# A change to a kernel

A Trainium2 kernel in raw Bass. Each change is traced through the code before it is run; then its result is given, and at the end why.

## The inputs

From the reference program:

~~~python
kernel_name = 'mk_perceiver_d1_seqx_r4_8ad4e3'
~~~

The reference program's inputs, by name, type and shape:

~~~text
x: float32 [16, 64, 512]
ctx_512: float32 [16, 1024, 128]
L0_xattn_Wq: float32 [2048, 512]
L0_xattn_w_kc_q: float32 [16, 128, 384]
L0_xattn_w_kc_kv: float32 [16, 128, 128]
L0_xattn_W_qr: float32 [16, 384, 64]
L0_xattn_W_kr: float32 [16, 128, 64]
L0_xattn_Wo: float32 [512, 2048]
L0_attn_w_qkv: float32 [2560, 512]
L0_attn_w_o: float32 [512, 2048]
L0_ffn_gate_weight: float32 [16, 512]
L0_ffn_expert_bias: float32 [16]
L0_ffn_gate_proj: float32 [16, 256, 512]
L0_ffn_up_proj: float32 [16, 256, 512]
L0_ffn_down_proj: float32 [16, 512, 256]
L0_ffn_shared_gate: float32 [256, 512]
L0_ffn_shared_up: float32 [256, 512]
L0_ffn_shared_down: float32 [512, 256]
~~~

## The kernel

This version passes the check below. Parts that the changes do not touch are left out, as marked.

~~~python
from contextlib import ExitStack
import numpy as np
import concourse.bass as bass
from concourse import mybir
F32 = mybir.dt.float32
F32R = mybir.dt.float32r
ALU = mybir.AluOpType
ACT = mybir.ActivationFunctionType
AX = mybir.AxisListType
P = 128
B, S, D = 16, 64, 512
T = B * S
NT = T // P
KC = D // P
EPS = 1e-5
BANK = 512
L, DC, H, R, CQ = 1024, 128, 16, 64, 384
# ... lines 18 to 22 left out
W_A = W_KQ + W_QR + W_Q
W_B = W_KR + W_KV + W_O
HQ, HKV, DH = 32, 4, 64
REP = HQ // HKV
# ... lines 27 to 32 left out
WCH = 5
# ... lines 34 to 41 left out
NE, TOPK, NG, TOPG, I = 16, 4, 4, 2, 256
GS = NE // NG
SCALING = 2.5
NIT = I // P
# ... lines 46 to 62 left out
def f32(ap):
    return ap.bitcast(F32)
# ... lines 65 to 68 left out
def rope_kv(pool, keep, b, j):
# ... lines 70 to 76 left out
    for half in range(2):
        dst = kt.rearrange("p (l h a two) -> p l h a two", h=2, a=quarter, two=2)[:, :, half]
        src = kv.rearrange("p (l h a two) -> p l h a two", h=2, a=quarter, two=2)[:, :, 1 - half]
# ... lines 80 to 84 left out
def build_queries(nc, ctx, sem, t, keep):
    x_d, w_pairs, qe_d = t["x"], t["w_pairs"], t["qe"]
    ident, F, h1T, eps_pow = keep["ident"], keep["F"], keep["h1T"], keep["eps_pow"]
    def sb(name, shape, dt=F32):
        return ctx.enter_context(nc.sbuf_tensor(name, shape, dt))
    XP = 4
    T_AT, C_AT = 4, 6
    raw = [sb(f"wraw{j}", [P, W_A + W_B]) for j in range(2)]
# ... lines 93 to 108 left out
    psT = ctx.enter_context(nc.psum_tensor("psT", [P, BANK], F32))
# ... lines 110 to 135 left out
    def _(sp):
        for a in range(XP):
            part = slice(a * NT // XP, (a + 1) * NT // XP)
            sp.dma_start(x_all[:, part, :], x_d[part].rearrange("t p c -> p t c")).then_inc(x_in[a], 16)
        for j in range(2):
            sp.dma_start(raw[j][:], w_pairs[j]).then_inc(w_in[j], 16)
        sp.dma_start(keep["rope_tab"], t["rope_x"]).then_inc(keep["tab_in"], 16)
        sp.dma_start(keep["kv_raw"], t["ctx"][0]).then_inc(keep["kv_in"], 16)
        sp.sem_inc(stage_out, 32)
        def step(p, j, more):
            if more:
                sp.wait_ge(c_mm, p + 1)
                sp.wait_ge(wB_ready, p + 1)
                sp.dma_start(raw[j][:], w_pairs[p + 2]).then_inc(w_in[j], 16)
# ... lines 150 to 167 left out
    def _(pool):
# ... lines 169 to 176 left out
        def split_low(j, q):
            pool.wait_ge(wB_hi, q + 1)
            pool.tensor_tensor(WB[j].lo, raw[j][:, W_A:], f32(WB[j].hi), ALU.subtract).then_inc(wB_ready, 1)
        pool.sem_inc(keep["rope_done"], 1)
# ... lines 181 to 193 left out
    def _(act):
        def split_high(j, n):
            act.wait_ge(w_in[j], 16 * n)
            act.copy(WB[j].hi, raw[j][:, W_A:]).then_inc(wB_hi, 1)
# ... lines 198 to 246 left out
    def _(dve):
        dve.sem_inc(e_free, 2)
        dve.sem_inc(f_free, 2)
# ... lines 250 to 256 left out
        def norm(tt):
            if tt >= 2:
                dve.wait_ge(h1_turned, tt - 1)
            dve.tensor_scalar(h[tt % 2][:], x_all[:, tt, :], mv[:, tt, 0:1], rstd[:, tt:tt + 1],
                              ALU.subtract, ALU.mult).then_inc(h1_made, 1)
        def fold_c(q):
            dve.wait_ge(c_hi, q + 1)
            dve.tensor_tensor(C.lo[:].rearrange("p k m -> p (k m)"), psC[:],
                              f32(C.hi[:].rearrange("p k m -> p (k m)")), ALU.subtract).then_inc(c_ready, 1)
# ... lines 266 to 268 left out
        for tt in range(NT):
            dve.wait_ge(h1_hi, tt + 1)
            dst = slice(tt * P, (tt + 1) * P)
            dve.tensor_tensor(h1T.lo[:, :, dst], (psE if tt % 2 else psQ)[:, 0, :].rearrange("p (k t) -> p k t", k=KC),
                              f32(h1T.hi[:, :, dst]), ALU.subtract).then_inc(h1_lo, 1)
# ... lines 274 to 277 left out
        def key_low(q):
# ... lines 279 to 281 left out
            dve.tensor_tensor(dst.lo[:, cols], psK[q % 2][:], f32(dst.hi[:, cols]),
                              ALU.subtract).then_inc(turned_free, 1)
        def step(p, ahead):
            for half in range(2):
                cols = slice(half * BANK, (half + 1) * BANK)
                dve.wait_ge(q_hi, 2 * p + half + 1)
                dve.tensor_tensor(Q.lo[:, cols], psQ[:, half], f32(Q.hi[:, cols]),
                                  ALU.subtract).then_inc(q_ready, 1)
# ... lines 290 to 292 left out
            for jj in range(2):
                for half in range(2):
                    bs = slice(half * B // 2, (half + 1) * B // 2)
                    dve.wait_ge(e_hi, 4 * p + 2 * jj + half + 1)
                    dve.tensor_tensor(stage_w[:, 1, bs, jj, :], psE[:, half].rearrange("p (b s) -> p b s", s=S),
                                      f32(stage_w[:, 0, bs, jj, :]), ALU.subtract).then_inc(e_free, 1)
# ... lines 299 to 302 left out
            for jj in range(2):
                dve.wait_ge(f_hi, 2 * p + jj + 1)
                dst = bass.ds(2 * p + jj, 1)
                dve.tensor_tensor(F.lo[:, dst, :], psF[:, jj:jj + 1], f32(F.hi[:, dst, :]),
                                  ALU.subtract).then_inc(f_free, 1)
# ... lines 308 to 313 left out
    def _(pe):
# ... lines 315 to 350 left out
        def step(p, j, ahead, n):
# ... lines 352 to 375 left out
            for jj in range(2):
                pe.wait_ge(f_free, 2 * p + jj + 1)
                kv, wo = W_KR + jj * DC, W_KR + W_KV + jj * D
                mm3(pe, psF[:, jj], WB[j].at(ALL, slice(kv, kv + DC)), WB[j].at(ALL, slice(wo, wo + D)),
# ... lines 380 to 394 left out
def turn_order(c, has_k):
    out = []
    for k in range(LT):
        out.append(("P", k))
        if c >= 2 and has_k and k in K_STEPS:
            out.append(("K", K_STEPS.index(k)))
        if k == R_STEP:
            out.append(("R", 0))
    return out
def turn_counts(has_k):
    at, split = {}, 0
    for c in range(HB):
        for what in turn_order(c, has_k):
            at[(c, *what)] = (len(at), split)
            split += what[0] != "R"
# ... lines 410 to 415 stand in the diff
    qe_d = t["qe"].rearrange("a b d p x -> b d a (p x)")
    def sb(name, shape, dt=F32):
        return ctx.enter_context(nc.sbuf_tensor(name, shape, dt))
# ... lines 419 to 428 left out
    XT, X1, HN = sb("x_tile", [P, D]), sb("x1_tile", [P, D]), sb("h2_tile", [P, D])
    H2 = sb("h2T_tile", [P, 2, D])
# ... lines 431 to 434 left out
    psS = [ctx.enter_context(nc.psum_tensor(f"psS{j}", [P, L], F32)) for j in range(2)]
    psT = [ctx.enter_context(nc.psum_tensor(f"psTr{j}", [P, BANK], F32)) for j in range(2)]
    psV = ctx.enter_context(nc.psum_tensor("psV", [P, BANK], F32))
    psX = ctx.enter_context(nc.psum_tensor("psX", [P, BANK], F32))
# ... lines 439 to 450 left out
    AT = {True: turn_counts(True), False: turn_counts(False)}
# ... lines 452 to 463 left out
    w_in, w_hi, w_ready = keep["wqkv_in"], keep["wqkv_hi"], keep["wqkv_ready"]
    block = ctx.enter_context(nc.Block())
    @block.sync
    def _(sp):
        for done in keep["cleared"]:
            sp.sem_clear(done)
# ... lines 470 to 474 left out
        def fill(r):
            sp.dma_start(t["xs_r"][r], t["zeros"]).then_inc(keep["fill_in"], 16)
        sp.wait_ge(stage_out, 32 * (NP + 1))
# ... lines 478 to 485 stand in the diff
                if not last:
                    sp.wait_ge(s_mm, RT * (HB * i + 3 + j))
                    load_qe(2 * i + 2 + j, j)
# ... lines 489 to 496 stand in the diff
        sp.wait_ge(turned, place(NT - 2, 2, "K", 1, True)[0])
        sp.wait_ge(kv_lo, B - 1)
# ... lines 499 to 503 left out
        for j in range(2):
            sp.wait_ge(w_ready, j + 1)
            sp.dma_start(keep["early"][j], t["w_qkv"][2 + j]).then_inc(w_in[2 + j], 16)
    @block.gpsimd
    def _(pool):
        pool.sem_inc(ct_lo, 1)
        def kv_low(b, j):
            pool.wait_ge(kv_hi, b + 1)
            pool.tensor_tensor(KV[j].lo.rearrange("p l d -> p (l d)"), kr[j],
                               f32(KV[j].hi.rearrange("p l d -> p (l d)")), ALU.subtract).then_inc(kv_lo, 1)
        def ctx_low(n, c):
            cols = (slice((c // 2) * H // 2, (c // 2 + 1) * H // 2), slice((c % 2) * S, (c % 2 + 1) * S))
            pool.wait_ge(ct_hi, n + 1)
            pool.tensor_tensor(CT.lo[:, cols[0], cols[1]], CX[:].rearrange("p (h s) -> p h s", s=S),
                               f32(CT.hi[:, cols[0], cols[1]]), ALU.subtract).then_inc(ct_lo, 1)
# ... lines 519 to 522 left out
        def iteration(i, first, last):
            for c in range(HB):
                n, j, hf, has_k, more = halves(i, c, last)
                if c == 3 and not first:
                    root(i - 1)
                if not (first and c == 0):
# ... lines 529 to 533 left out
                if c < 2 and not last:
                    if first:
# ... lines 536 to 544 left out
    def _(act):
        act.sem_inc(exp_done, 2)
        act.sem_inc(x1_out, 16)
        act.sem_inc(h2_out, 16)
# ... lines 549 to 575 left out
        def turned_k(slot, j, q, count):
            act.wait_ge(turned, count)
            act.copy(KT[j].hi[:, q * BANK:(q + 1) * BANK], psT[slot][:]).then_inc(turned_hi, 1)
# ... lines 579 to 581 left out
        def iteration(i, first, last):
            for c in range(HB):
                n, j, hf, has_k, more = halves(i, c, last)
                for k in range(LT):
                    g = place(i, c, "P", k, has_k)
                    slot = AT[has_k][(c, "P", k)][0] % 2
                    act.wait_ge(turned, g[0])
                    wait(act, pv_done, LT * n + k - PTN + 1 if k >= PTN else LT * n - LT + (LT - 2, LT - 1, LT - 3)[k] + 1)
                    act.copy(PT[k % PTN].hi[:], psT[slot][:]).then_inc(turned_hi, 1)
# ... lines 591 to 599 left out
                    if k == R_STEP:
                        g = place(i, c, "R", 0, has_k)
                        slot = AT[has_k][(c, "R", 0)][0] % 2
                        act.wait_ge(turned, g[0])
                        act.copy(RB[:], psT[slot][:]).then_inc(rows_made, 1)
# ... lines 605 to 621 left out
    def _(dve):
        dve.sem_inc(turned_free, 2)
        dve.sem_inc(cx_done, 1)
        dve.sem_inc(x1_made, 1)
        dve.sem_inc(h2_lo, 1)
# ... lines 627 to 630 left out
        def lo_part(hi_count, out, slot, hi):
            dve.wait_ge(turned_hi, hi_count)
            dve.tensor_tensor(out, psT[slot][:], f32(hi), ALU.subtract).then_inc(turned_free, 1)
# ... lines 634 to 641 left out
        def aggregate(tt):
            dve.wait_ge(ln2, 3 * tt + 1)
            dve.sem_inc(ln2_seen, 1)
# ... lines 645 to 648 left out
        def norm(tt):
            dve.wait_ge(rstd2, tt + 1)
            dve.tensor_scalar(HN[:], X1[:], mv[:, 0:1], rstd[:], ALU.subtract, ALU.mult).then_inc(h2_made, 1)
        def h2_low(tt):
            dve.wait_ge(h2_hi, tt + 1)
            dve.tensor_tensor(H2[:, 1, :].bitcast(F32R), psX[:], H2[:, 0, :], ALU.subtract).then_inc(h2_lo, 1)
        LN_STEPS = {(2, 4): residual, (2, 5): stats, (2, 6): aggregate, (2, 7): variance, (3, 0): norm}
        def wqkv_low(c):
            dve.wait_ge(w_hi, c + 1)
            dve.tensor_tensor(W[c].lo, keep["early"][c], f32(W[c].hi), ALU.subtract).then_inc(w_ready, 1)
# ... lines 659 to 690 left out
        for part in LN_STEPS.values():
# ... lines 692 to 694 left out
    def _(pe):
# ... lines 696 to 703 left out
        def turn(slot, src):
            for q in range(BANK // P):
                last = pe.transpose(psT[slot][:, q * P:(q + 1) * P], src(q), ident[:])
            last.then_inc(turned, 1)
        def turn_k(slot, j, at):
            turn(slot, lambda q: kr[j][:, (4 * at + q) * P:(4 * at + q + 1) * P])
# ... lines 710 to 741 left out
        def iteration(i, first, last):
            for c in range(HB):
                n, j, hf, has_k, more = halves(i, c, last)
                for k in range(LT):
# ... lines 746 to 748 left out
                    if k % 2 == 0 and more:
                        if k == 0 and c == 0:
                            pe.wait_ge(turned_free, FIRST + 2 if first else place(i - 1, 3, "K", 1, True)[2])
# ... lines 752 to 756 left out
                    if c >= 2 and has_k and k in K_STEPS:
                        q = K_STEPS.index(k)
# ... lines 759 to 764 left out
                    heads = HEADS_AT[c].get(k, ()) if c == 3 or not first else ()
# ... lines 766 to 774 left out
                    if not first and (c, k) == TURN_H2_AT:
# ... lines 776 to 778 left out
        tiles(pe, iteration)
        project(NT - 1, range(H // 4, H))
        turn_h2(NT - 1)
# ... lines 782 to 788 stand in the diff
        return ctx.enter_context(nc.sbuf_tensor(name, shape, dt))
    ws = keep["ws"]
    W = [Shared(ws, c * WSZ, (KC, BANK)) for c in range(WCH)]
# ... lines 792 to 798 stand in the diff
    mask_f, mask = sb("mask_f", [P, BANK]), ws[:, AT_CONST:AT_CONST + BANK]
    ident_r = ws[:, AT_CONST + BANK:AT_CONST + BANK + P]
    HT = [shaped(ws[:, AT_KV + j * HTZ:AT_KV + (j + 1) * HTZ], (2, KC, P)) for j in range(2)]
    QR = sb("q_terms", [P, 2, BANK])
    KR = sb("k_terms", [P, 2, HKV * DH])
    QN, KN = sb("q_rope", [P, BANK]), sb("k_rope", [P, HKV * DH])
    QB = [sb(f"qT{j}", [P, REP, 2, S]) for j in range(2)]
    KB = [sb(f"kTs{j}", [P, HKV, S]) for j in range(2)]
    VB = [Shared(ws, AT_VB + j * VBZ, (2, HKV, 2, DH)) for j in range(2)]
# ... lines 808 to 813 left out
    psS = [ctx.enter_context(nc.psum_tensor(f"psSs{j}", [P, REP, S], F32)) for j in range(2)]
    psP = ctx.enter_context(nc.psum_tensor("psP", [P, REP // 2, P], F32))
    psQ = ctx.enter_context(nc.psum_tensor("psQs", [P, BANK], F32))
    psK = ctx.enter_context(nc.psum_tensor("psK", [P, BANK], F32))
    psT, psTk = (ctx.enter_context(nc.psum_tensor(n, [P, BANK], F32)) for n in ("psTq", "psTk"))
    psO = ctx.enter_context(nc.psum_tensor("psO", [P, BANK], F32))
    w_in = keep["wqkv_in"]
    tab_in = sem("tabs_in")
    ht_in, w_hi, w_ready = keep["ht_in"], keep["wqkv_hi"], keep["wqkv_ready"]
# ... lines 823 to 831 left out
    ao_out = keep["ao_out"]
    def order_k(tt):
        return (HKV + 1) * tt
    def order_q(tt, g):
        return (HKV + 1) * tt + g + 1
    def halves(ap):
        return ap.rearrange("p (h two x) -> p h two x", two=2, x=DH // 2)
    def plan(i, v, last):
# ... lines 840 to 845 stand in the diff
        with eng.Fori(1, NT // 2 - 1) as i:
            for v in range(GI):
                step(i, v, False)
        for v in range(GI):
            step(NT // 2 - 1, v, True)
    block = ctx.enter_context(nc.Block())
    @block.sync
    def _(sp):
# ... lines 854 to 865 stand in the diff
                    sp.wait_ge(ao_out[j], 16 * HKV)
                for j in range(2):
                    sp.dma_start(keep["early"][j].rearrange("p k c -> p (k c)"),
                                 t["ao"][j].rearrange("p h x -> p (h x)")).then_inc(keep["a_in"][j], 16)
            if g == 1 and ahead(GI):
                sp.wait_ge(q_mm, u + 3)
                if isinstance(u, int) and u == 1:
                    sp.wait_ge(keep["h2_out"], 16 * NT + 16)
                sp.dma_start(f32(HT[v // HKV]).rearrange("p a k x -> p a (k x)"),
# ... lines 875 to 883 stand in the diff
                         AO[j][:].rearrange("p (a x) -> p a x", x=P)).then_inc(ao_out[j], 16)
        turns(sp, step)
        store(NGRP - 1, NT - 1, HKV - 1, 1)
    @block.gpsimd
    def _(pool):
# ... lines 889 to 910 left out
        def step(i, v, last):
            u, tt, g, ahead = plan(i, v, last)
            if ahead(3):
# ... lines 914 to 927 stand in the diff
            pool.wait_ge(wo_in[c], 16)
            pool.tensor_copy(WO[c].hi, wo_raw[c]).then_inc(wo_hi, 1)
        turns(pool, step)
    @block.scalar
    def _(act):
        def high(c):
            act.wait_ge(w_in[c], 16)
            act.copy(W[c].hi, raw[c]).then_inc(w_hi, 1)
        def turned(order, dst, n):
            act.wait_ge(t_mm, order + 1)
            src = (psT if n == REP else psTk)[:, 0:n * DH].rearrange("p (h b s) -> p h b s", b=2, s=S)
            for a in range(2):
                for b in range(2):
                    rows = slice(b * DH, (b + 1) * DH)
                    to = dst[rows, a:n:2, b, :] if n == REP else dst[rows, a:n:2, :]
                    act.copy(to, src[a * DH:(a + 1) * DH, :, b, :]).then_inc(t_out, 1)
# ... lines 944 to 948 left out
        def v_high(tt, dst):
            act.wait_ge(k_terms, 3 * tt + 3)
            wait(act, pv_mm, HKV * (tt - 1))
            for b in range(2):
                v = psK[b * S:(b + 1) * S, HKV * DH:].rearrange("p (g x) -> p g x", x=DH)
                for a in range(2):
                    act.copy(dst.hi[a * S:(a + 1) * S, b, :, a, :], v).then_inc(v_hi, 1)
        def attn_out(u, i, v):
            act.wait_ge(pv_mm, u + 1)
            wait(act, ao_out[v % 2], 16 * (GI // 2 * i + v // 2))
# ... lines 959 to 967 left out
        turned(order_k(0), KB[0], HKV)
# ... lines 969 to 971 left out
        def step(i, v, last):
            u, tt, g, ahead = plan(i, v, last)
            if g == 1 and ahead(3):
                v_high(tt + 1, VB[1 - v // HKV])
            if ahead(2):
                if g == 2:
                    turned(order_k(tt + 1), KB[1 - v // HKV], HKV)
                turned(order_q(tt + (g + 2) // HKV, (g + 2) % HKV), QB[v % 2], REP)
# ... lines 980 to 984 left out
            if isinstance(u, int) and u == 1:
                act.wait_ge(keep["h2_out"], 16 * NT + 16)
            if not (isinstance(u, int) and u == 0):
# ... lines 988 to 991 left out
    def _(dve):
        def terms(src, dst, rows, scaled, made):
            x, cs, sn = halves(src), halves(dst[:, 0]), halves(dst[:, 1])
# ... lines 995 to 1001 left out
        def terms_k(tt):
            dve.wait_ge(kv_mm, tt + 1)
            wait(dve, k_roped, tt)
            terms(psK[:, 0:HKV * DH], KR, HKV, 1, k_terms)
        def terms_q(u, src=psQ[:]):
# ... lines 1007 to 1009 left out
        def low(c):
            dve.wait_ge(w_hi, c + 1)
            dve.tensor_tensor(W[c].lo, raw[c], f32(W[c].hi), ALU.subtract).then_inc(w_ready, 1)
# ... lines 1013 to 1018 left out
        def v_low(tt, dst):
            dve.wait_ge(v_hi, 4 * tt + 4)
            for b in range(2):
                v = psK[b * S:(b + 1) * S, HKV * DH:].rearrange("p (g x) -> p g x", x=DH)
                for a in range(2):
                    rows = slice(a * S, (a + 1) * S)
                    dve.tensor_tensor(dst.lo[rows, b, :, a, :], v, f32(dst.hi[rows, b, :, a, :]),
                                      ALU.subtract).then_inc(v_lo, 1)
# ... lines 1027 to 1038 left out
        def step(i, v, last):
# ... lines 1040 to 1047 left out
            dve.tensor_tensor(PT[v % 2].lo[:], psP[:], f32(PT[v % 2].hi[:]), ALU.subtract).then_inc(p_lo, 1)
            if last and v - 2 in WO_SPLIT:
                c = WO_SPLIT.index(v - 2)
                dve.wait_ge(wo_hi, c + 1)
                dve.tensor_tensor(WO[c].lo, wo_raw[c], f32(WO[c].hi), ALU.subtract).then_inc(wo_lo, 1)
# ... lines 1053 to 1056 left out
            if last and v == GI - 1:
                dve.wait_ge(wo_hi, HQ // 2 // KC + 1)
                dve.tensor_tensor(AS.lo, a_first, f32(AS.hi), ALU.subtract).then_inc(wo_lo, 1)
        turns(dve, step)
    @block.tensor
    def _(pe):
        def product(tt, j, n, c, out, made):
            pe.wait_ge(w_ready, c + 1)
# ... lines 1065 to 1076 left out
        def turn(dst, src, n, made, count, before):
            pe.wait_ge(made, count)
            wait(pe, t_out, before)
            for q in range(n // 2):
                last = pe.transpose(dst[:, q * P:(q + 1) * P], src[:, q * P:(q + 1) * P], ident[:])
            last.then_inc(t_mm, 1)
        def turn_k(tt):
            turn(psTk, KN, HKV, k_roped, tt + 1, 4 * order_k(tt - 1) + 4)
# ... lines 1085 to 1102 left out
        def values(u, tt, g, j, v_of):
# ... lines 1104 to 1106 left out
            for b in range(2):
                tokens = slice(b * S, (b + 1) * S)
                v = tuple(part[:, b, g].rearrange("p a d -> p (a d)") for part in (v_of.hi, v_of.lo))
# ... lines 1110 to 1122 left out
        def step(i, v, last):
            u, tt, g, ahead = plan(i, v, last)
            g1, kt1 = (g + 1) % HKV, (v + 1) // HKV % 2
            t3, g3 = tt + (g + 3) // HKV, (g + 3) % HKV
            j3, n3 = (v + 3) // HKV % 2, i + 1 + (v + 3) // GI
            if ahead(3):
# ... lines 1129 to 1131 left out
                pe.wait_ge(w_ready, g3 + 2)
                pe.wait_ge(ht_in[j3], 16 * n3)
            for k in range(KC):
# ... lines 1135 to 1139 left out
                if ahead(1) and k == 0:
                    scores_mask(u + 1, tt + (g + 1) // HKV, g1, (v + 1) % 2)
                if ahead(1):
                    scores(g1, (v + 1) % 2, kt1, range(2 * k, 2 * k + 2))
            if ahead(2):
                if g == 2:
                    turn_k(tt + 1)
                turn_q(u + 2, tt + (g + 2) // HKV, (g + 2) % HKV)
            turn_probs(u, v % 2)
            if not (isinstance(u, int) and u == 0):
                values(u - 1, tt if g else tt - 1, (g - 1) % HKV, (v - 1) % 2, VB[(v - 1) // HKV % 2])
        turns(pe, step)
        values(NGRP - 1, NT - 1, HKV - 1, 1, VB[1])
SLOT = 2 * (2 * KC * I + NIT * D)
NSLOT = 5
# ... lines 1155 to 1164 stand in the diff
C_CNT = C_E + NE
C_STEP = C_CNT + NT
C_REAL = C_STEP + NE
C_END = C_REAL + NE
def _route_rows(bias):
    tri = (np.arange(NE)[None, :] < np.arange(NE)[:, None]).astype(np.float32)
    tri_g = (np.arange(NG)[None, :] < np.arange(NG)[:, None]).astype(np.float32)
    slot = np.arange(NE) % NSLOT
    step = np.where(np.arange(NE) == NE - 1, 0, np.where(slot == NSLOT - 1, 1 - NSLOT, 1)) * SLOT
# ... lines 1174 to 1177 left out
def build_moe(nc, ctx, sem, t, keep):
    ident, eps_pow = keep["ident"], keep["eps_pow"]
    a_in, fill_in = keep["a_in"], keep["fill_in"]
    nh = HQ // 2
    hh = nh // 2
    gu = 2 * KC * I
    wcol = gu + NIT * D
    def sb(name, shape, dt=F32):
        return ctx.enter_context(nc.sbuf_tensor(name, shape, dt))
    early, ahead = keep["early_all"], keep["ahead_all"]
    acc = sb("acc", [P, NT, D])
# ... lines 1189 to 1194 left out
    HN = sb("h3_rows", [P, HR, D])
# ... lines 1196 to 1230 left out
    pb = [ctx.enter_context(nc.psum_tensor(f"bank{j}", [P, BANK], F32)) for j in range(8)]
# ... lines 1232 to 1234 left out
    WO = [Shared(WS, c * WSZ, (KC, D)) for c in range(nh // KC)]
    a1 = 2 * nh * D
# ... lines 1237 to 1240 left out
    raw = [ahead[:, j * wcol:(j + 1) * wcol] for j in range(2)]
    shared = 3 * SLOT
    hd0 = 2 * SLOT
    Hd = [WS[:, hd0 + j * NIT * T:hd0 + (j + 1) * NIT * T].rearrange("p (i x) -> p i x", x=T) for j in range(2)]
# ... lines 1245 to 1247 left out
    XT = [tuple(part[:, j * KC:(j + 1) * KC, :] for part in (AS0.hi, AS0.lo)) for j in range(2)]
    ht = h3[1][:, KC - 1, :].rearrange("p (j a i x) -> p j a i x", j=2, a=2, i=NIT)
# ... lines 1250 to 1256 left out
    con_in, gate_in, raw_in = sem("con_in"), sem("gate_in3"), [sem(f"raw_in{j}") for j in range(2)]
    pool_in = [sem(f"pool_in{j}") for j in range(2)]
    a_hi, a_lo, proj_half = sem("a_hi"), sem("a_lo"), sem("proj_half")
    x2_made, ln3, ln3_seen, rstd3, h3_made = sem("x2_made"), sem("ln3"), sem("ln3_seen"), sem("rstd3"), sem("h3_made")
    h3_turned, h3_hi, h3_lo = sem("h3_turned"), sem("h3_hi"), sem("h3_lo")
    gate_hi, gate_lo, logit_mm, sig_made = sem("gate_hi"), sem("gate_lo"), sem("logit_mm"), sem("sig_made")
    route, sel_made, prefix_mm, pos_made = sem("route"), sem("sel_made"), sem("prefix_mm"), sem("pos_made")
# ... lines 1264 to 1270 stand in the diff
    x_in = [sem(f"xs_in{j}") for j in range(XR)]
    x_turned, xt_hi, xt_lo = sem("x_turned"), sem("xt_hi"), sem("xt_lo")
    g_mm, g_silu, g_prod = sem("g_mm"), sem("g_silu"), sem("g_prod")
# ... lines 1274 to 1277 left out
    M = 2 * NIT
    def turned_cols(tt):
        return slice(tt * P, (tt + 1) * P)
    block = ctx.enter_context(nc.Block())
    @block.sync
    def _(sp):
# ... lines 1284 to 1290 left out
        sp.dma_start(raw[0], t["w_exp"][0]).then_inc(raw_in[0], 16)
        sp.dma_start(raw[1], t["w_exp"][1]).then_inc(raw_in[1], 16)
        sp.dma_start(acc[:, NT // 2:, :], t["x1"][NT // 2:].rearrange("t p c -> p t c")).then_inc(x1_in[1], 16)
        for tt in range(2, NT):
            sp.wait_ge(a_lo, 2 * tt - 2)
            if tt == NT - 1:
                for j in range(2):
                    sp.wait_ge(keep["ao_out"][j], 16 * NGRP // 2)
            sp.dma_start(A[tt % 2], t["ao"][tt]).then_inc(a_in[tt % 2], 16)
            if tt == 4:
                sp.wait_ge(sh_lo, 1)
                sp.dma_start(raw[0], t["w_exp"][2]).then_inc(raw_in[0], 16)
# ... lines 1303 to 1305 left out
        def block_at(i):
            return sp.value_load(tab[0:1, 2 * NTILE + i:2 * NTILE + i + 1], min_val=0, max_val=NBLK - 1)
        def landed(i):
            sp.wait_ge(y_out[i % YR], 16 * (i // YR + 1))
            sp.sem_inc(y_landed, 1)
# ... lines 1311 to 1330 left out
    def _(pool):
        def ao_low(q):
            tt, hf = q // 2, q % 2
            pool.wait_ge(a_hi, q + 1)
            pool.tensor_tensor(AS[q][1], A[tt % 2][:, hf * hh:(hf + 1) * hh, :], f32(AS[q][0]),
                               ALU.subtract).then_inc(a_lo, 1)
# ... lines 1337 to 1341 left out
                pool.wait_ge(pos_made, tt + 1)
            pool.indirect_dma_start(rows, bass.IndirectOffsetOnAxis(ap=pos_i[:, tt, k:k + 1], axis=0),
                                    HN[:, tt % HR, :], None).then_inc(scattered[tt % HR], 16)
# ... lines 1345 to 1355 stand in the diff
        pool.wait_ge(fill_in, 16 * NBLK // NT)
        for tt in range(NT):
            root(tt)
# ... lines 1359 to 1367 left out
                scatter(tt - 2, 3)
        for tt in range(NT - 2, NT):
            for k in range(TOPK):
# ... lines 1371 to 1384 stand in the diff
                pool.wait_ge(d_mm, NT)
            else:
# ... lines 1387 to 1397 stand in the diff
            k, tt = g // NT, g % NT
            if tt == 0:
                e = NE - TOPK + k
                pool.wait_ge(y_landed, pool.value_load(cum_i[0:1, e:e + 1], min_val=1, max_val=NTILE + 1))
                pool.sem_inc(gather_free, 1)
# ... lines 1403 to 1409 left out
    def _(act):
# ... lines 1411 to 1421 left out
        act.sem_inc(a_hi, 1)
# ... lines 1423 to 1425 left out
        for tt in range(NT):
# ... lines 1427 to 1434 left out
            if tt == 1:
                act.wait_ge(raw_in[0], 16)
                act.wait_ge(proj_half, 1)
                act.copy(WS[:, shared:shared + wcol], raw[0]).then_inc(sh_hi, 1)
        h3_high(NT - 1)
        act.wait_ge(proj_half, 2 * NT)
        act.wait_ge(raw_in[1], 16)
        act.copy(WS[:, 0:wcol], raw[1]).then_inc(e0_hi, 1)
        sigmoid(NT - 1)
        for m in range(M):
            cols = slice(m // NIT * BANK, (m // NIT + 1) * BANK)
# ... lines 1446 to 1449 left out
            act.copy(Hd[0][:, m % NIT, cols], HF[m % 2]).then_inc(hid_hi, 1)
# ... lines 1451 to 1454 left out
        def silu(i):
            act.wait_ge(g_mm, i + 1)
            wait(act, g_prod, i - 1)
            act.activation(SG[i % 2][:, 0:I], psG[i % 2][:, 0:I], ACT.Silu).then_inc(g_silu, 1)
        def ht_high(i):
            act.wait_ge(h_turned, i + 1)
            wait(act, tile_done, i)
            act.copy(HT[i % 2][0], psHT[i % 2][:, 0:I].rearrange("p (k x) -> p k x", k=NIT)).then_inc(ht_hi, 1)
# ... lines 1463 to 1477 left out
    def _(dve):
# ... lines 1479 to 1486 left out
        def x2_stats(tt):
# ... lines 1488 to 1492 left out
            dve.sem_inc(ln3_seen, 1)
            dve.bn_stats(st[j][:], x2).then_inc(ln3, 1)
            dve.wait_ge(ln3, 3 * tt + 1)
            dve.sem_inc(ln3_seen, 1)
# ... lines 1497 to 1506 left out
        def h3_low(tt):
            dst = turned_cols(tt)
            dve.wait_ge(h3_hi, tt + 1)
            dve.tensor_tensor(h3[1][:, :, dst], psH[tt % 2][:].rearrange("p (k x) -> p k x", k=KC),
                              f32(h3[0][:, :, dst]), ALU.subtract).then_inc(h3_lo, 1)
# ... lines 1512 to 1554 left out
        def table_cols():
# ... lines 1556 to 1571 left out
            dve.sem_inc(cols_made, 1)
# ... lines 1573 to 1576 left out
        def sort_slots(step):
            big = [P, NT, TOPK, TOPK]
            src, dst = ((pos_all, pos_s), (cw, cw_s))[step > 5]
# ... lines 1580 to 1597 left out
        def hidden_low(m):
            cols = slice(m // NIT * BANK, (m // NIT + 1) * BANK)
            dve.wait_ge(hid_hi, m + 1)
            dve.tensor_tensor(Hd[1][:, m % NIT, cols], HF[m % 2], f32(Hd[0][:, m % NIT, cols]),
                              ALU.subtract).then_inc(hid_lo, 1)
        dve.sem_inc(tile_done, 1)
        dve.sem_inc(y_landed, 1)
        dve.wait_ge(gate_hi, 1)
        dve.tensor_tensor(gate.lo[:], gate_f[:], f32(gate.hi[:]), ALU.subtract).then_inc(gate_lo, 1)
        for j in range(2):
            dve.wait_ge(keep["ao_out"][j], 16 * NGRP // 2)
        free(dve.memset(seen[0][:], 0.0))
        dve.wait_ge(con_in, 64)
        for tt in range(NT):
# ... lines 1612 to 1622 left out
            if tt == 1:
                dve.wait_ge(sh_hi, 1)
                dve.tensor_tensor(WS[:, shared + wcol:shared + 2 * wcol], raw[0], f32(WS[:, shared:shared + wcol]),
                                  ALU.subtract).then_inc(sh_lo, 1)
        last = NT - 1
# ... lines 1628 to 1640 left out
        dve.tensor_tensor(WS[:, wcol:2 * wcol], raw[1], f32(WS[:, 0:wcol]), ALU.subtract).then_inc(e0_lo, 1)
# ... lines 1642 to 1649 left out
        def xt_low(i):
            dve.wait_ge(xt_hi, i + 1)
            dve.tensor_tensor(XT[i % 2][1], psXT[i % 2][:].rearrange("p (k x) -> p k x", k=KC), f32(XT[i % 2][0]),
                              ALU.subtract).then_inc(xt_lo, 1)
        def gated(i):
            dve.wait_ge(g_silu, i + 1)
            wait(dve, h_turned, i - 1)
            dve.tensor_tensor(HF[i % 2][:, 0:I], psG[i % 2][:, I:2 * I], SG[i % 2][:, 0:I], ALU.mult).then_inc(g_prod, 1)
        def ht_low(i):
            dve.wait_ge(ht_hi, i + 1)
            dve.tensor_tensor(HT[i % 2][1], psHT[i % 2][:, 0:I].rearrange("p (k x) -> p k x", k=NIT),
                              f32(HT[i % 2][0]), ALU.subtract).then_inc(ht_lo, 1)
# ... lines 1662 to 1683 left out
    def _(pe):
# ... lines 1685 to 1767 left out
        for tt in range(NT):
            if tt % (NT // 2) == 0:
                pe.wait_ge(hid_lo, (tt // (NT // 2) + 1) * NIT)
            wait(pe, acc_made, tt - 1)
            for k in range(NIT):
                cols = turned_cols(tt)
                last = mm3(pe, psD[tt % 2][:], (Hd[0][:, k, cols], Hd[1][:, k, cols]), shared_w(gu + k * D, D),
                           k == 0, k == NIT - 1)
# ... lines 1776 to 1778 left out
        def gate_up(i, off, ks):
# ... lines 1780 to 1784 left out
            for k in ks:
                w = tuple(WS[:, bass.ds(off + (part * wcol + k * 2 * I), 2 * I)] for part in range(2))
# ... lines 1787 to 1789 left out
        def turn_h(i):
            pe.wait_ge(g_prod, i + 1)
            wait(pe, ht_lo, i - 1)
            for k in range(NIT):
                last = pe.transpose(psHT[i % 2][:, k * P:(k + 1) * P], HF[i % 2][:, k * P:(k + 1) * P], ident[:])
            last.then_inc(h_turned, 1)
        def down(i, off):
# ... lines 1797 to 1800 left out
            for k in range(NIT):
                w = tuple(WS[:, bass.ds(off + (part * wcol + gu + k * D), D)] for part in range(2))
                last = mm3(pe, psD[i % 2][:], (HT[i % 2][0][:, k, :], HT[i % 2][1][:, k, :]), w, k == 0, k == NIT - 1)
            last.then_inc(tile_done, 1)
        before = None
        for i in range(NTILE):
            ready = pe.value_load(tab[0:1, i:i + 1], min_val=1, max_val=NE)
            off = pe.value_load(tab[0:1, NTILE + i:NTILE + i + 1], min_val=0, max_val=(NSLOT - 1) * SLOT)
            pe.wait_ge(w_ready, ready)
# ... lines 1810 to 1820 left out
def build(nc, t):
    outer = ExitStack()
    with outer:
        def sem(name):
            return outer.enter_context(nc.semaphore(name))
        first = ExitStack()
        def sem_first(name):
            keep["cleared"].append(first.enter_context(nc.semaphore(name)))
            return keep["cleared"][-1]
        ident = outer.enter_context(nc.sbuf_tensor("ident", [P, P], F32))
        eps_pow = outer.enter_context(nc.sbuf_tensor("eps_pow", [P, 1], F32))
        keep = {"ident": ident, "eps_pow": eps_pow, "cleared": []}
        early = outer.enter_context(nc.sbuf_tensor("early", [P, 4, LT * DC], F32))
        keep["ws"] = outer.enter_context(nc.sbuf_tensor("w_slots", [P, WS_ALL], F32R))
        keep["early_all"] = early[:].rearrange("p a x -> p (a x)")
        keep["early"] = [early[:, 2 * j:2 * j + 2].rearrange("p a (k c) -> p (a k) c", c=BANK) for j in range(2)]
        keep["kv_raw"], keep["kv_term"] = early[:, 0], early[:, 3]
        keep["rope_tab"] = early[:, 1].rearrange("p (a x) -> p a x", a=2)
        for name in ("tab_in", "kv_in", "rope_part", "rope_done", "fill_in", "stage_out", "qe_tail", "turned",
# ... lines 1840 to 1846 stand in the diff
            second = attn.enter_context(nc.sbuf_tensor("kv_rope_second", [P, LT * DC], F32))
            keep["kv_rope"] = [early[:, 2], second[:]]
# ... lines 1849 to 1856 stand in the diff
        keep["ahead"] = [ahead[:, c] for c in range(W_AHEAD)]
# ... lines 1858 to 1863 stand in the diff
    kq = w_kc_q.reshape(NP, 2, P, QT, P).transpose(0, 4, 1, 3, 2).reshape(NP, P, W_KQ)
    qr = W_qr.reshape(NP, 2, QT, P, R).transpose(0, 3, 1, 2, 4).reshape(NP, P, W_QR)
    wq = Wq.reshape(NP, 2, P, D).transpose(0, 2, 1, 3).reshape(NP, P, W_Q)
    kr = W_kr.transpose(0, 2, 1).reshape(NP, P, P)
    kv = w_kc_kv.reshape(NP, 2, P, DC).transpose(0, 2, 1, 3).reshape(NP, P, W_KV)
    wo = Wo.T.reshape(NP, 2, P, D).transpose(0, 2, 1, 3).reshape(NP, P, W_O)
# ... lines 1870 to 1885 left out
def kernel(x, ctx_512, L0_xattn_Wq, L0_xattn_w_kc_q, L0_xattn_w_kc_kv, L0_xattn_W_qr, L0_xattn_W_kr,
# ... lines 1887 to 1898 left out
    gu = np.stack([gates, ups], 1).reshape(NE + 1, 2, I, KC, P).transpose(0, 4, 3, 1, 2)
    dn = downs.reshape(NE + 1, D, NIT, P).transpose(0, 3, 2, 1)
    arrays = {
        "x": A(x).reshape(NT, P, D),
# ... lines 1903 to 1915 left out
        "zeros": np.zeros((NT, P, D), np.float32),
        "w_exp": np.concatenate([gu.reshape(NE + 1, P, 2 * KC * I), dn.reshape(NE + 1, P, NIT * D)], 2),
# ... lines 1918 to 1920 left out
    t = {n: nc.dram_tensor(n, a.shape, F32, kind="ExternalInput").ap() for n, a in arrays.items()}
    t["out"] = nc.dram_tensor("out", (NT, P, D), F32, kind="ExternalOutput").ap()
    t["qe"] = nc.dram_tensor("qe", (2, B, P, NP, 2 * S), F32).ap()
    t["x1"] = nc.dram_tensor("x1", (NT, P, D), F32).ap()
# ... lines 1925 to 1930 stand in the diff
    return r.results[0]["out"].reshape(B, S, D)
~~~

## The check

Each version is built for the chip and then run in the instruction-level simulator with its race detector on. The run must end, and the outputs must be finite and agree with the reference within bounds. A version can fail by a data race, a semaphore race, a deadlock, NaN or inf, wrong values, a read of memory that it has not written, or a refusal by the build. The simulator fills memory that was never written with NaN and refuses most reads of bytes that still belong to an earlier tile.

## Change 1, to the kernel above

~~~diff
--- before.py
+++ after.py
@@ -410,6 +410,7 @@
     return at
 TURNS, SPLITS = len(turn_counts(True)), sum(w[1] != "R" for w in turn_counts(True))
 FIRST = 4
+FILLS = 3
 def build_cross(nc, ctx, sem, t, keep):
     ident, F, eps_pow = keep["ident"], keep["F"], keep["eps_pow"]
     kv_d, x_d, x1_d, h2_d = t["ctx"], t["x"], t["x1"], t["h2T"]
@@ -478,8 +479,9 @@
         load_qe(1, 1)
         sp.dma_start(XT[:], x_d[0]).then_inc(xt_in, 16)
         def iteration(i, first, last):
+            if not (first or last):
+                fill(FILLS * i - FILLS)
             if not last:
-                fill(2 * i)
                 for j in range(2):
                     load_kv(2 * i + 2 + j)
             for j in range(2):
@@ -489,8 +491,8 @@
                 if j == 0 and not first:
                     sp.wait_ge(x1_made, i + 1)
                     sp.dma_start(XT[:], x_d[i]).then_inc(xt_in, 16)
-            if not last:
-                fill(2 * i + 1)
+                if not (first or last):
+                    fill(FILLS * i - FILLS + 1 + j)
         tiles(sp, iteration)
         sp.wait_ge(rope_done, B + 1)
         sp.dma_start(keep["early"][0], t["w_qkv"][0]).then_inc(keep["wqkv_in"][0], 16)
@@ -782,7 +784,9 @@
 NGRP = NT * HKV
 GI = 2 * HKV
 WO_SPLIT = (2, 3, 4, 5)
-WO_STEPS = (2, 4, 6, 7)
+WO_STEPS = (0, 1, 2, 3)
+PIECES, PIECE = 3, KC * BANK // 2
+PRE_FIRST, PRE_STEP, NPRE = 7, 2, NT - 3
 def build_self(nc, ctx, sem, t, keep):
     ident, wo_in = keep["ident"], keep["wo_in"]
     def sb(name, shape, dt=F32):
@@ -792,7 +796,11 @@
     a_first = keep["early_all"][:, 0:HQ // 4 * P].rearrange("p (h x) -> p h x", x=P)
     raw = keep["early"] + keep["early"] + keep["ahead"][:1]
     tab = sb("rope_s_tab", [P, 2, 3, DH // 2])
-    wo_raw = keep["ahead"] + [sb("wo_last", [P, KC, BANK])[:]]
+    wo_raw = [sb("wo_first", [P, KC, BANK])[:]] + keep["ahead"]
+    sets = [a.rearrange("p k x -> p (k x)") for a in keep["ahead"]]
+    p_raw, p_high = ([a[:, j * PIECE:(j + 1) * PIECE] for a in sets] for j in range(2))
+    p_in, p_out = keep["pre_in"], keep["pre_out"]
+    pre_seen, pre_hi, pre_lo = sem("pre_seen"), sem("pre_hi"), sem("pre_lo")
     WO = [Shared(ws, c * WSZ, (KC, D)) for c in range(HQ // 2 // KC)]
     AS = Shared(ws, AT_A, (HQ // 4, P))
     wo_hi, wo_lo = sem("wo_hi"), sem("wo_lo")
@@ -840,6 +848,14 @@
         def ahead(k):
             return not last or v + k < GI
         return GI * i + v, 2 * i + v // HKV, v % HKV, ahead
+    def group(i, v):
+        return 2 * i - 1 + v // HKV
+    def has_group(i, v, last):
+        return not last and not (isinstance(i, int) and v < HKV)
+    def has_before(i, v):
+        return not (isinstance(i, int) and i == 0) and not (i_last(i) and v >= HKV)
+    def i_last(i):
+        return isinstance(i, int) and i == NT // 2 - 1
     def turns(eng, step):
         for v in range(GI):
             step(0, v, False)
@@ -854,12 +870,15 @@
         sp.dma_start(tab[:], t["rope_s"]).then_inc(tab_in, 16)
         sp.dma_start(mask_f[:], t["mask"]).then_inc(tab_in, 16)
         sp.dma_start(raw[4], t["w_qkv"][4]).then_inc(w_in[4], 16)
+        for done in keep["cleared_later"]:
+            sp.sem_clear(done)
         def step(i, v, last):
             u, tt, g, ahead = plan(i, v, last)
-            if isinstance(u, int) and u in WO_STEPS:
-                c = WO_STEPS.index(u)
-                if c == 0:
-                    sp.wait_ge(w_ready, WCH)
+            pre_moves(i, v, last)
+            if last and v in WO_STEPS:
+                c = WO_STEPS.index(v)
+                if c:
+                    sp.wait_ge(p_out[c - 1], 32 * NPRE)
                 sp.dma_start(wo_raw[c], t["w_o"][:, c * KC:(c + 1) * KC, :]).then_inc(wo_in[c], 16)
             if last and v == 2:
                 for j in range(2):
@@ -875,9 +894,22 @@
                              t["h2T"][tt + 2]).then_inc(ht_in[v // HKV], 16)
             if not (isinstance(u, int) and u == 0):
                 store(u - 1, tt if g else tt - 1, (g - 1) % HKV, (v - 1) % 2)
-            if g == 2 and not last and not isinstance(i, int):
-                r = 2 * NT - 4 + 2 * i + v // HKV
-                sp.dma_start(t["xs_r"][r], t["zeros"]).then_inc(keep["fill_in"], 16)
+        def pre_moves(i, v, last):
+            g = v % HKV
+            if g < PIECES and has_before(i, v):
+                m = group(i, v) - 1
+                sp.wait_ge(pre_lo, PIECES * m + g + 1)
+                for part, src in enumerate((p_high[g], p_raw[g])):
+                    sp.dma_start(t["w_pre"][m, part, g], src).then_inc(p_out[g], 16)
+            if g >= 1 and has_group(i, v, last):
+                m = group(i, v)
+                if isinstance(i, int):
+                    if v == HKV + 1:
+                        sp.wait_ge(w_ready, WCH)
+                else:
+                    sp.wait_ge(p_out[g - 1], 32 * m)
+                sp.dma_start(p_raw[g - 1], t["w_exp"][PRE_STEP * m + PRE_FIRST + 1, :, (g - 1) * PIECE:g * PIECE]).then_inc(
+                    p_in[g - 1], 16)
         def store(u, tt, g, j):
             sp.wait_ge(ao_made, u + 1)
             sp.dma_start(t["ao"][tt, :, g * KC:(g + 1) * KC, :],
@@ -914,14 +946,29 @@
                 if g == 1:
                     rope_k(tt + 1)
                 rope_q(u + 3, tt + (g + 3) // HKV, (g + 3) % HKV)
+            if g == 3 and has_group(i, v, last):
+                pre_low(group(i, v), 0)
+            if g < 2 and has_before(i, v):
+                pre_low(group(i, v) - 1, g + 1)
             if ahead(1):
                 norm(u + 1, (v + 1) % 2)
+            if g >= 2 and has_group(i, v, last):
+                pre_high(group(i, v), g - 2)
+            if g == 0 and has_before(i, v):
+                pre_high(group(i, v) - 1, 2)
             if last and v in WO_SPLIT:
                 wo_high(WO_SPLIT.index(v))
             if last and v == GI - 2:
                 pool.wait_ge(q_mm, NGRP)
                 pool.wait_ge(keep["a_in"][0], 16)
                 pool.tensor_copy(AS.hi, a_first).then_inc(wo_hi, 1)
+        def pre_high(m, j):
+            pool.wait_ge(p_in[j], 16 * m + 16)
+            pool.sem_inc(pre_seen, 1)
+            pool.tensor_copy(p_high[j].bitcast(F32R), p_raw[j]).then_inc(pre_hi, 1)
+        def pre_low(m, j):
+            pool.wait_ge(pre_hi, PIECES * m + j + 1)
+            pool.tensor_tensor(p_raw[j].bitcast(F32R), p_raw[j], p_high[j], ALU.subtract).then_inc(pre_lo, 1)
         def wo_high(c):
             pool.wait_ge(kv_mm, NT)
             pool.wait_ge(q_mm, NGRP - HKV + c)
@@ -1155,10 +1202,13 @@
 NTILE = NT * TOPK + NE - 1
 DUMMY = 2 * NT
 NBLK = NE * NT + DUMMY
-assert NBLK // NT == 2 * NT - 2 + 2 * (NT // 2 - 2)
+assert NBLK // NT == FILLS * (NT - 2)
 XR, YR, HR = 4, 3, 3
 SORT_AT = 8
 ON_WAY = 3
+WHOLE = tuple(PRE_FIRST + PRE_STEP * m for m in range(NPRE))
+SPLIT = tuple(e for e in range(1, NE) if e not in WHOLE)
+assert WHOLE[-1] == NE - 1 and PIECES * PIECE == 2 * KC * I + NIT * D
 C_BIAS, C_TRI, C_TRIG, C_DIAG = 0, NE, NE + NE * NE, NE + NE * NE + NG * NG
 C_K = C_DIAG + GS * GS
 C_E = C_K + TOPK
@@ -1264,7 +1314,7 @@
     scattered, slot_free = [sem(f"scattered{j}") for j in range(HR)], sem("slot_free")
     cols_made, row_mm, table_made = sem("cols_made"), sem("row_mm"), sem("table_made")
     sh_hi, sh_lo, e0_hi, e0_lo = sem("sh_hi"), sem("sh_lo"), sem("e0_hi"), sem("e0_lo")
-    pool_hi, w_ready = sem("pool_hi"), sem("w_ready")
+    pool_hi, w_ready, whole_in = sem("pool_hi"), sem("w_ready"), sem("whole_in")
     a_mm, silu_made, prod_made, hid_hi, hid_lo = (
         sem(n) for n in ("a_mm", "silu_made", "prod_made", "hid_hi", "hid_lo"))
     d_mm, acc_made = sem("d_mm"), sem("acc_made")
@@ -1345,11 +1395,18 @@
         def slot(e):
             at = e % NSLOT * SLOT
             return WS[:, at:at + wcol], WS[:, at + wcol:at + 2 * wcol]
-        def expert_low(e):
-            pool.tensor_tensor(slot(e)[1], raw[(e + 1) % 2], f32(slot(e)[0]), ALU.subtract).then_inc(w_ready, 1)
-        def expert_load(e):
-            pool.wait_ge(w_ready, e - 1)
-            pool.dma_start(raw[(e + 1) % 2], t["w_exp"][e + 1]).then_inc(pool_in[e % 2], 16)
+        def expert_low(e, j):
+            pool.tensor_tensor(slot(e)[1], raw[j % 2], f32(slot(e)[0]), ALU.subtract).then_inc(w_ready, 1)
+        def expert_load(j):
+            pool.wait_ge(w_ready, SPLIT[j - 2] + 1 if j >= 2 else 1)
+            pool.dma_start(raw[j % 2], t["w_exp"][SPLIT[j] + 1]).then_inc(pool_in[j % 2], 16)
+        def whole_load(e):
+            for part in range(2):
+                pool.dma_start(f32(slot(e)[part]).rearrange("p (s c) -> p s c", s=PIECES),
+                               t["w_pre"][WHOLE.index(e), part].rearrange("s p c -> p s c")).then_inc(whole_in, 16)
+        def whole_ready(e):
+            pool.wait_ge(whole_in, 32 * (WHOLE.index(e) + 1))
+            pool.sem_inc(w_ready, 1)
         pool.sem_inc(a_lo, 1)
         ao_low(1)
         ao_low(2)
@@ -1371,14 +1428,19 @@
                 scatter(tt, k)
         pool.wait_ge(e0_lo, 1)
         pool.sem_inc(w_ready, 1)
-        expert_load(2)
+        expert_load(1)
         for e in range(1, NE):
             if e == NSLOT:
                 pool.wait_ge(table_made, 2)
-            if e == 1:
-                pool.wait_ge(raw_in[0], 32)
-            else:
-                pool.wait_ge(pool_in[e % 2], 16 * (e // 2))
+            if e in SPLIT:
+                j = SPLIT.index(e)
+                if j == 0:
+                    pool.wait_ge(raw_in[0], 32)
+                else:
+                    pool.wait_ge(pool_in[j % 2], 16 * ((j + 1) // 2))
+            if e == WHOLE[0]:
+                for j in range(PIECES):
+                    pool.wait_ge(keep["pre_out"][j], 32 * NPRE)
             if e == 1:
                 pool.wait_ge(proj_half, 2 * NT)
             elif e < NSLOT:
@@ -1387,11 +1449,17 @@
                 pool.wait_ge(tile_done, pool.value_load(cum_i[0:1, e - NSLOT:e - NSLOT + 1], min_val=1,
                                                         max_val=NTILE + 1))
             pool.sem_inc(slot_free, 1)
-            pool.tensor_copy(slot(e)[0], raw[(e + 1) % 2]).then_inc(pool_hi, 1)
-            pool.wait_ge(pool_hi, e)
-            expert_low(e)
-            if e + 2 < NE:
-                expert_load(e + 2)
+            if e in WHOLE:
+                whole_load(e)
+                continue
+            pool.tensor_copy(slot(e)[0], raw[j % 2]).then_inc(pool_hi, 1)
+            if e - 1 in WHOLE:
+                whole_ready(e - 1)
+            pool.wait_ge(pool_hi, j + 1)
+            expert_low(e, j)
+            if j + 2 < len(SPLIT):
+                expert_load(j + 2)
+        whole_ready(NE - 1)
         pool.wait_ge(w_ready, NE)
         pool.wait_ge(sorted_made, 1)
         for g in range(NT * TOPK):
@@ -1840,7 +1908,7 @@
                      "turned_hi", "turned_free", "x1_out", "h2_out", "wqkv_hi", "wqkv_ready"):
             keep[name] = sem(name)
         for name, n in (("qe_in", 2), ("ht_in", 2), ("wqkv_in", HQ // REP + 1), ("wo_in", W_AHEAD + 1), ("a_in", 2),
-                        ("ao_out", 2)):
+                        ("ao_out", 2), ("pre_in", 3), ("pre_out", 3)):
             keep[name] = [sem(f"{name}{j}") for j in range(n)]
         with ExitStack() as attn:
             keep["F"] = Shared(keep["ws"], AT_F, (H, D))
@@ -1849,8 +1917,13 @@
             with ExitStack() as ctx:
                 keep["h1T"] = Shared(keep["ws"], AT_QE, (KC, T))
                 build_queries(nc, ctx, sem_first, t, keep)
+            keep["cleared_later"] = []
+            second_sems = ExitStack()
+            def sem_second(name):
+                keep["cleared_later"].append(second_sems.enter_context(nc.semaphore(name)))
+                return keep["cleared_later"][-1]
             with ExitStack() as ctx:
-                build_cross(nc, ctx, sem, t, keep)
+                build_cross(nc, ctx, sem_second, t, keep)
         first.close()
         ahead = outer.enter_context(nc.sbuf_tensor("w_ahead", [P, W_AHEAD, KC, BANK], F32))
         keep["ahead_all"] = ahead[:].rearrange("p c k x -> p (c k x)")
@@ -1858,6 +1931,7 @@
         keep["gate_f"] = outer.enter_context(nc.sbuf_tensor("gate_f", [P, KC, NE], F32))
         with ExitStack() as ctx:
             build_self(nc, ctx, sem, t, keep)
+        second_sems.close()
         with ExitStack() as ctx:
             build_moe(nc, ctx, sem, t, keep)
 def _pack_pairs(w_kc_q, W_qr, Wq, W_kr, w_kc_kv, Wo):
@@ -1925,6 +1999,7 @@
     t["h2T"] = nc.dram_tensor("h2T", (NT, P, 2, D), F32).ap()
     t["ao"] = nc.dram_tensor("ao", (NT, P, HQ // 2, P), F32).ap()
     t["xs"] = nc.dram_tensor("xs", (NBLK, P, D), F32).ap()
+    t["w_pre"] = nc.dram_tensor("w_pre", (NPRE, 2, PIECES, P, PIECE), F32).ap()
     t["xs_r"] = t["xs"].rearrange("(r b) p c -> r b p c", b=NT)
     build(nc, t)
     r = run(nc, [arrays], core_ids=[0])
~~~

### Trace

1. Diff in order.
- `FILLS = 3`; fills of `xs_r` move into cross iterations 1..6, and the fills in the self stage go.
- `WO_STEPS` becomes last-iteration steps (0,1,2,3). `wo_raw` is `wo_first` plus three `ahead` sets. New views `p_raw`, `p_high`; semaphores `pre_in`, `pre_out`, `pre_seen`, `pre_hi`, `pre_lo`.
- `group`, `has_group`, `has_before`, `i_last`; SP `pre_moves`; Pool `pre_high`, `pre_low`.
- MoE: `WHOLE`, `SPLIT`, `whole_in`, `whole_load`, `whole_ready`, and an expert loop over `j`.
- Cross semaphores come from `sem_second`, are cleared in self and closed before MoE. DRAM `w_pre` is added.

2. Fills. NT=8 and NBLK=16*8+16=144, so 18 fills. Iteration 1 gives rows 0, 1, 2; iteration 3 gives 6, 7, 8; iteration 6 gives 15, 16, 17. The assert is 18 == 3*6. `pool.wait_ge(fill_in, 16 * NBLK // NT)` asks 288 = 18*16. Closed.

3. Shapes. PIECE = 4*512/2 = 1024; three pieces are 3072 = 2*4*256 + 2*512, as the assert says. Each `ahead` set has 2048 columns: raw in 0:1024, high in 1024:2048. `wo_first` replaces `wo_last` at equal size, so SBUF does not grow.

4. Groups. NPRE=5. i=0, v=4..7 is group 0; i=1 is 1 and 2; i=2 is 3 and 4; i=3 starts none. `has_before` is false at i=0, gives groups 0 and 1 at i=1, and group 4 at i=3, v<4. Loads take `w_exp[2m+8]` = 8, 10, ..., 16, which are experts 7, 9, ..., 15 since index 0 is the shared one. The array has 17 entries. Closed.

5. Does the first load overwrite `raw[4]`, which is `ahead[0]`? At i=0, v=5 SP waits `w_ready >= WCH`, the fifth low part, whose operation reads `raw[4]`. `ahead[1]` and `ahead[2]` are first written at u=6 and 7, after SP's `h2_out` wait at u=1; formerly they were written at u=4 and 6. Nothing gets earlier.

6. Pool order for group m: g=2 high0 (`p_in[0]`, loaded by SP at g=1); g=3 low0 then high1; next g=0 low1 then high2; next g=1 low2. `pre_low` waits 3m+1, 3m+2, 3m+3, exactly the high count each time. SP stores at next g=0, 1, 2 on `pre_lo` 3m+1, 3m+2, 3m+3. For m=0: 1, 2, 3; m=2: 7, 8, 9; m=4: 13, 14, 15. Matched.

7. Reuse. A new piece load waits `p_out[g-1] >= 32*m`, which is both stores of every earlier group, in full. The Trainium skill warns that a partial count from two DMAs sharing a semaphore proves nothing; only full totals are used here. `p_high` is rewritten after `p_in >= 16*m+16`, a load which itself followed those stores. `p_in[j]` never has two DMAs in flight. In-place `pre_low` uses identical elements and waits for the high copy, so Pool read-after-write is covered.

8. Can SP and Pool wait on each other? SP step u needs Pool work from step u-1; Pool step u needs a load that SP issued in step u-1, before that step's `store`. The `HT` load for tile tt+2, at SP step 4tt+1, is first used by PE at step 4tt+5. No cycle appears.

9. Output weights. Last v=0: `wo_first`, no earlier user. v=1, 2, 3: waits `p_out[0..2] >= 160`, whose last stores are issued at v=0, 1, 2 just before. Pool consumes c=0..3 at v=2..5, so each load is already issued. The wait also orders later MoE writes into `ahead`, because every set is overwritten only after its stores have landed.

10. SPLIT = 1,2,3,4,5,6,8,10,12,14. j=0 waits `raw_in[0] >= 32`. j=1 waits `pool_in[1]` 16; j=2 `pool_in[0]` 16; j=3 `pool_in[1]` 32; j=9 `pool_in[1]` 80, its fifth load. `expert_load(j)` waits for the low part of SPLIT[j-2], the previous user of that raw half. `pool_hi >= j+1` counts only split copies. The inner `for j in range(PIECES)` runs at e=7, which ends in `continue`, so it spoils no index.

11. Whole experts. e=7 goes to slot 2 after `tile_done` says expert 2 is finished. Before it Pool waits all `pre_out` at 160, so `w_pre` is written. Part 0 is high and part 1 is low, matching `slot(e)`. `whole_in` is waited at 32, 64, ..., 160 before the next pair starts. `whole_ready(7)` precedes `expert_low(8)`, so `w_ready` rises in expert order; expert 15 is announced after the loop. At e=8 Pool needs only expert 3 done, so PE waiting on expert 7 is no cycle.

12. Can `whole_ready`'s `pool.sem_inc(w_ready, 1)` pass an unfinished `expert_low`? At e=6, 8 and 10 the following `expert_load` waits for that low part. For e=12 and 14, `j + 2 < len(SPLIT)` is false and that wait is missing. Expert 13 is announced after its DMAs and the e=14 copy is issued; expert 15 after its DMAs. The Trainium skill states that a sequencer increment is no completion signal, so reordering is conceivable: `w_ready` could read 13 with low(12) still running. Against it, 3 MiB (8 µs or more) must land between, and `whole_load` itself is issued from Pool behind that work. At the stated 2.6 cycles an element, low(12) takes about 6.7 µs. Both increments come from Pool in program order. This stays an open risk, with no printed line ordering it strictly.

13. Semaphores. `cleared_later` repeats the `cleared` scheme one stage on. SP clears in the self block, after the cross block has ended; the handles return before MoE. DMA semaphores that cross that boundary (`h2_out`, `x1_out`, `ht_in`, `wqkv_in`, `fill_in`) belong to `keep` and are not cleared. The cross-local declarations are left out, so the printed lines show no live one.

14. Weighing. Counts, slots, DRAM contents and reuse all agree. The riskiest new access is PE's read of the low half of expert 12 or 14 under the `w_ready` count of step 12; a strict detector would call it a semaphore race. The riskiest data move, `w_pre` read back into slots, is closed by `pool.wait_ge(keep["pre_out"][j], 32 * NPRE)`. The forecast is a pass, with the semaphore race as the main alternative.

Verdict before the run: it passes the check (chance of passing: 69 in 100).

### Result

The version failed with a semaphore race.

~~~text
SemaphoreRace: Pool (I-9428) increments semaphore 254:w_ready from 13 to 14 and is not ordered after PE (I-16455)'s wait for it >= 13, which can be met by Pool (I-9400) (incremented it to 13) and also by this update: on hardware the wait may pass after either.
~~~

## Trying a fix

Step 12 found it: `expert_low(12)` is Pool's I-9400, raising `w_ready` to 13; `whole_ready(13)` is I-9428, raising it to 14 without waiting for that completion. Experts 14 and 15 repeat it. `whole_ready(e)` must wait for count e before its own increment.

~~~diff
--- before.py
+++ after.py
@@ -1406,4 +1406,5 @@
                                t["w_pre"][WHOLE.index(e), part].rearrange("s p c -> p s c")).then_inc(whole_in, 16)
         def whole_ready(e):
+            pool.wait_ge(w_ready, e)
             pool.wait_ge(whole_in, 32 * (WHOLE.index(e) + 1))
             pool.sem_inc(w_ready, 1)
~~~

Count e means experts 0 to e-1 are ready, so the increment to e+1 now follows every increment it builds on: 12 before 13, 14 before 15. All of those come from earlier Pool instructions, at e = 7 the count is 7 already, and no wait cycle can form. The main remaining risk is a second fault in the later expert loop or the gather stage that this race hid. Chance of passing: 88 in 100.

The patched version passed the check.

The run confirms that one wait in `whole_ready` satisfies the check, and the second fault named as a risk did not appear; the patched version was not run on a chip. The patch cures the fault. At e = 7 and for experts 9 and 11 it adds nothing, since `expert_load` has already waited for that count. It gives up Pool's freedom to announce experts 13 and 15 before the preceding low part completes.

## Why change 1 failed

An increment that a wait did not count is safe when it is ordered after that wait, or after the increments that the wait counted. The bare `sem_inc` for expert 13 had neither order. The Trainium skill (PSUM) gives the reason: a sequencer increment can fire before dispatched work completes. Before the change, each increment after expert 0's was attached to its own `expert_low`, behind a `pool_hi` wait for a copy issued after the previous low part.

On a chip, however, the 3 MiB load of expert 13 is issued after `expert_low(12)` and must land first; whether the overlap ever happens is not run.

The trace in hindsight. Step 12 reached the exact fault, then discounted it with durations ("about 6.7 µs" against "8 µs or more") and with "Both increments come from Pool in program order". Neither is a wait. The check has a race detector that asks for order, and the step itself had cited that a sequencer increment is no completion signal. Step 14 even wrote that a strict detector would call it a semaphore race, yet forecast a pass.

Step 11 was false where it said "so `w_ready` rises in expert order": that holds for issue, not for completion. The printed body of `whole_ready`, a wait on `whole_in` followed by a bare `sem_inc`, and the condition `if j + 2 < len(SPLIT):` before `expert_load` were enough to settle both. The recounted figures of steps 2, 4, 6, 9 and 10 hold.

To carry over. When a counting semaphore gets both increments attached to Pool operations and bare `sem_inc` calls, find for each bare one what orders it: either it comes after the wait that did not count it, or a wait or an explicit drain proves that the increments which that wait counted have arrived. Include the last trips, where a conditional load and its wait drop out. Do not close that gap with durations.
